# A change to a kernel

A Trainium2 kernel in raw Bass. Each change is traced through the code before it is run; then its result is given, and at the end why.

## The inputs

From the reference program:

~~~python
kernel_name = 'mk_gnn_resnorm_d2_gnn_r8_b892a2'
~~~

The reference program's inputs, by name, type and shape:

~~~text
x: float32 [12500, 32]
src: int32 [200000]
dst: int32 [200000]
edge_attr_3: float32 [200000, 3]
edge_attr_32: float32 [200000, 32]
edge_attr_4: float32 [200000, 4]
edge_weight: float32 [200000]
L0_gnn_W1: float32 [32, 64]
L0_gnn_b1: float32 [64]
L0_gnn_W2: float32 [64, 256]
L0_gnn_b2: float32 [256]
L0_gnn_si_w0: float32 [8, 8]
L0_gnn_si_w1: float32 [8, 8]
L1_gnn_w1: float32 [1, 64]
L1_gnn_b1: float32 [64]
L1_gnn_w2: float32 [64, 384]
L1_gnn_b2: float32 [384]
~~~

## The kernel

This version passes the check below. Parts that the changes do not touch are left out, as marked.

~~~python
from contextlib import ExitStack
from math import pi, sqrt
import numpy as np
import concourse.bass as bass
from concourse import mybir
F32, BF16, I32, U8 = mybir.dt.float32, mybir.dt.bfloat16, mybir.dt.int32, mybir.dt.uint8
ALU = mybir.AluOpType
ACT = mybir.ActivationFunctionType
AX_X = mybir.AxisListType.X
P = 128
N_NODES, N_EDGES = 12500, 200000
MUL, FEAT = 8, 32
HID = 64
TILES = 16
CHUNK = TILES * P
RING = 2
CHUNKS = -(-N_EDGES // (CHUNK * RING)) * RING
ROUNDS = CHUNKS // RING
EDGES = CHUNKS * CHUNK
SETS = 4
SET = CHUNK // SETS
GROUP_TILES = 4
GROUPS = TILES // GROUP_TILES
N_GROUPS = CHUNKS * GROUPS
GROUP = GROUP_TILES * P
BLOCKS = -(-N_NODES // P)
PASSES_ALL = BLOCKS
FAR = float(4 * BLOCKS * P)
SELF_CHUNKS = -(-BLOCKS // 4)
FETCH_PARTS = (48, 40, 40)
FETCH_LOAD = 16
FETCH_EVERY = len(FETCH_PARTS)
FETCH_CHUNKS = RING * FETCH_EVERY
FETCH_ROUNDS = FETCH_CHUNKS // RING
FETCHES = ROUNDS // FETCH_ROUNDS
LN_EPS = 1e-5
PIECES = (slice(0, 25), slice(25, 50), slice(50, 74), slice(74, BLOCKS))
MM = MUL * MUL
W_PATHS, PATHS = (4, 7), (6, 7)
HALF_TILES = (4, 2)
HALVES = tuple(TILES // h for h in HALF_TILES)
PLAN = TILES + 2 * GROUPS
PE_SUMS = (((0, 8),), ((0, 6), (6, 12)))
PE_TILES = (8, 12)
BANKS = (1, 2)
LAST_TILES = -(-(N_EDGES - (CHUNKS - 1) * CHUNK) // GROUP) * GROUP_TILES
LAST_HALVES = tuple(LAST_TILES // h for h in HALF_TILES)
MLP_LOADS = (1, 2)
GEO = (4, 9)
FRAME_TILES = RING * TILES
EARLY_TILES = 1184
FRAME_STEPS = 17
# ... lines 53 to 62 left out
class Steps:
    def __init__(self, eng, sem, base=0):
        self.eng, self.sem, self.base, self.n = eng, sem, base, 0
    def done(self, instruction):
        instruction.then_inc(self.sem, 1)
        self.n += 1
        return self.n
    def need(self, n):
        self.eng.wait_ge(self.sem, self.base + n)
BODY_STEPS, PROLOGUE_STEPS, TAIL_STEPS = (8, 9), (7, 8), (8, 10)
def build(nc, x, x_nodes, x_self, src, dst, dst_rows, sh, feat, rel, dist, identity, w1_0, b1_0, w2_0, si, w1_1, b1_1,
          w2_1, src_fetched, out):
    x1 = nc.dram_tensor("x1_rows", [BLOCKS * P, FEAT], F32).ap()
    frame_dram = nc.dram_tensor("frames", [P, CHUNKS * TILES * GEO[1]], F32).ap()
    fetch_dram = nc.dram_tensor("fetch_offsets", [FETCHES, RING * P], I32).ap()
    off_dram = nc.dram_tensor("window_offsets", [N_GROUPS], I32).ap()
    rem_dram = nc.dram_tensor("window_remainders", [N_GROUPS], F32).ap()
    with ExitStack() as ctx:
        def sb(name, shape, dt=F32):
            return ctx.enter_context(nc.sbuf_tensor(name, shape, dt))
        def psum(name, shape, dt=F32):
            return ctx.enter_context(nc.psum_tensor(name, shape, dt))
        def sem(name):
            return ctx.enter_context(nc.semaphore(name))
        def slots(make):
            return [make(z) for z in range(RING)]
        table = sb("table", [P, BLOCKS + 1, FEAT])
# ... lines 90 to 113 left out
        frame_tmp = sb("frame_tmp", [P, 5, FRAME_TILES])
        dst_i = sb("dst_i", [P, 4 * GROUP], I32)
        dst_t = sb("dst_t", [P, CHUNKS * TILES], I32)
        rem_sb = sb("rem_sb", [P, N_GROUPS])
        si_sb = sb("si_sb", [P, P])
# ... lines 119 to 121 left out
        span = sb("span", [P, 4])
        fetch_index = sb("fetch_index", [1, RING * P], I32)
        fetch_all = sb("fetch_all", [FETCHES, RING * P], I32)
        fetched = slots(lambda z: sb(f"fetched{z}", [P, FEAT]))
        span_max = sb("span_max", [P, 2])
        fits = sb("fits", [P, 1])
        passes_f = sb("passes_f", [P, 1])
        passes_i = sb("passes_i", [P, 1], I32)
        start_i = sb("start_i", [P, 4], I32)
        off_i = sb("off_i", [P, 4], I32)
        rem_i = sb("rem_i", [P, 4], I32)
        rem_f = sb("rem_f", [P, 4])
        src_sb = slots(lambda z: sb(f"src{z}", [P, TILES], I32))
        geo_sb = slots(lambda z: sb(f"geo{z}", [P, TILES * max(GEO)]))
        mlp_sb = slots(lambda z: sb(f"mlp{z}", [P, CHUNK // 2]))
        rows = slots(lambda z: sb(f"rows{z}", [P, TILES, FEAT]))
        hidden = sb("hidden", [P, RING, CHUNK // 2])
        plan_sb = slots(lambda z: sb(f"slot_plan{z}", [P, PLAN]))
        gap = sb("gap", [P, TILES, P], BF16)
        onehot = slots(lambda z: sb(f"onehot{z}", [P, TILES, P], BF16))
        last_part = slots(lambda z: sb(f"last_part{z}", [P, TILES, FEAT], BF16))
        turned_end, paths_end = TILES * 9 * MUL, TILES * PATHS[1] * MUL
        t_a, t_b = (arena[:, a * turned_end:(a + 1) * turned_end] for a in range(2))
        q_sb, sums = ([arena[:, 2 * turned_end + (a * RING + z) * paths_end:2 * turned_end + (a * RING + z + 1) * paths_end]
                       for z in range(RING)] for a in range(2))
        split = slots(lambda z: sb(f"split{z}", [P, GROUPS, 2 * FEAT]))
        msg = slots(lambda z: sb(f"msg{z}", [P, TILES, FEAT]))
        rest = slots(lambda z: sb(f"rest{z}", [P, TILES, FEAT]))
        prod = sb("prod", [P, TILES * PATHS[1] * MM])
        xs = prod[:, 0:SELF_CHUNKS * P].rearrange("p (s c) -> p s c", c=P)
# ... lines 152 to 180 left out
        out_stored = sem("out_stored")
        setup_steps = sem("setup_steps")
        gather_turns = sem("gather_turns")
        dve_turns = sem("dve_turns")
        windows_moved = sem("windows_moved")
        indices_loaded = sem("indices_loaded")
        row_fetched = sem("row_fetched")
        fetch_turns = sem("fetch_turns")
        offsets_scaled = sem("offsets_scaled")
        offsets_stored = sem("offsets_stored")
        class LayerSemaphores:
            def __init__(self, n):
                self.per_chunk = []
                def ring(name, count=1):
                    made = slots(lambda z: sem(f"l{n}_{name}{z}"))
                    self.per_chunk += [(semaphore, count) for semaphore in made]
                    return made
                self.src_loaded = ring("src_loaded", 16)
                self.geo_loaded = ring("geo_loaded", 16)
                self.mlp_loaded = ring("mlp_loaded", 16 * MLP_LOADS[n])
                self.rows_gathered = slots(lambda z: sem(f"l{n}_rows_gathered{z}"))
                self.counts_reset = sem(f"l{n}_counts_reset")
                self.tile_moved = ring("tile_moved", 16)
                self.rows_read = ring("rows_read")
                self.rows_copied = ring("rows_copied")
                self.q_completed = ring("q_completed")
                self.geo_used = ring("geo_used")
                self.geo_copied = ring("geo_copied")
                self.hidden_summed = ring("hidden_summed", 2)
                self.hidden_ready = ring("hidden_ready", 2)
                self.weights_ready = ring("weights_ready", HALVES[n])
                self.weights_used = ring("weights_used", HALVES[n])
                self.products_summed = ring("products_summed", BANKS[n])
                self.sums_copied = ring("sums_copied", BANKS[n])
                self.messages_ready = ring("messages_ready")
                self.rest_ready = ring("rest_ready")
                self.parts_ready = ring("parts_ready")
                self.onehot_ready = ring("onehot_ready")
                self.scattered = ring("scattered")
# ... lines 220 to 224 left out
        layers = [LayerSemaphores(0), LayerSemaphores(1)]
        def upper_row(ap):
            return ap.bitcast(BF16)[:, 1::2]
        def upper(ap):
            return ap.bitcast(BF16)[:, :, 1::2]
        def products(n):
            return prod[:, 0:PE_TILES[n] * PATHS[n] * MM].rearrange("p (i h t c) -> p i h t c", i=MUL, h=2 - n, t=PE_TILES[n])
        def products_oi(n):
            return prod[:, PE_TILES[n] * PATHS[n] * MM:TILES * PATHS[n] * MM].rearrange(
                "p (h t c i) -> p h t c i", i=MUL, h=2 - n, t=TILES - PE_TILES[n])
        def summed_by_dve(n, q):
            return q * HALF_TILES[n] >= PE_TILES[n]
        def sums_by_half(n, z):
            return sums[z][:, 0:TILES * PATHS[n] * MUL].rearrange("p (h t c) -> p h t c", h=2 - n, t=TILES)
        block = ctx.enter_context(nc.Block())
        squares = [prod[:, SELF_CHUNKS * P:SELF_CHUNKS * P + EARLY_TILES * 3].rearrange("p (t c) -> p t c", c=3),
                   hidden[:].rearrange("p z c -> p (z c)")[:, 0:(CHUNKS * TILES - EARLY_TILES) * 3].rearrange(
                       "p (t c) -> p t c", c=3)]
        square_tiles = [slice(0, EARLY_TILES), slice(EARLY_TILES, CHUNKS * TILES)]
        def passes(eng):
            eng.wait_ge(windows_known, 1)
            return eng.value_load(passes_i[0:1, 0:1], min_val=1, max_val=PASSES_ALL)
        def round_of(eng, j, i):
            return eng.snap(j * ROUNDS + (i + 1))
        def next_chunk(z, r):
            return 1 - z, r + z
        @block.sync
        def _(sp):
            sp.dma_start(fetch_all[:], src_fetched).then_inc(loaded["fetch"], 16)
# ... lines 254 to 264 left out
            sp.dma_start(dst_t[:], dst).then_inc(loaded["dst"], 16)
            for s in layers:
                for semaphore, count in s.per_chunk:
                    sp.sem_inc(semaphore, count)
            sp.sem_inc(frames_stored, 16)
            sp.dma_start(rel_sb[:], rel).then_inc(loaded["rel"], 16)
            def load_source(n, z, r, k):
                s = layers[n]
                sp.wait_ge(s.rows_read[z], r)
                sp.dma_start(src_sb[z][:], src[bass.ds(k, 1)].rearrange("k p t -> p (k t)")
                             ).then_inc(s.src_loaded[z], 16)
            def load_mlp(n, z, r, k):
                s = layers[n]
                if n == 0:
                    sp.wait_ge(s.hidden_summed[z], r * 2)
                    sp.dma_start(mlp_sb[z][:, 0:SET], feat[bass.ds(k, 1)].rearrange("k p c -> p (k c)")
                                 ).then_inc(s.mlp_loaded[z], 16)
                else:
                    sp.wait_ge(s.hidden_ready[z], r * 2)
                    for a in range(2):
                        sp.dma_start(mlp_sb[z][a * HID:(a + 1) * HID, :],
                                     dist[bass.ds(k, 1), a, :].broadcast_to([HID, CHUNK // 2])
                                     ).then_inc(s.mlp_loaded[z], 16)
            def fetch_rows(n, a, part):
                rows_as_bytes = (x if n == 0 else x1).bitcast(U8).rearrange("r c -> (r c)")
                row = FEAT * 4
                end = sum(FETCH_PARTS[:part + 1])
                for p in range(end - FETCH_PARTS[part], end, FETCH_LOAD):
                    _, offsets = nc.values_load_multi_w_load_instructions(
                        fetch_index[0:1, a * P + p:a * P + min(p + FETCH_LOAD, end)], engines=(mybir.EngineType.SP,),
                        min_val=0, max_val=(N_NODES - 1) * row,
                        skip_runtime_bounds_check_because="the indices of the edges' sources are rows of the table")
                    for i, offset in enumerate(offsets):
                        sp.dma_start(fetched[a][p + i:p + i + 1, :].bitcast(U8),
                                     rows_as_bytes[bass.ds(offset, row)].unsqueeze(0)).then_inc(row_fetched, 16)
            def move_tile(n, a, r):
                s = layers[n]
                sp.wait_ge(row_fetched, 16 * P)
                sp.sem_clear(row_fetched)
                sp.wait_ge(s.rows_read[a], r)
                sp.wait_ge(s.rows_copied[a], r)
                sp.dma_start(rows[a][:, TILES - 1, :], fetched[a][:]).then_inc(s.tile_moved[a], 16)
            def stream(n, count):
                s = layers[n]
                with sp.Fori(0, count) as j:
                    with sp.Fori(0, FETCHES) as h:
                        f = sp.snap(j * FETCHES + h + 1 + n * (count * FETCHES))
                        r0 = round_of(sp, j, h * FETCH_ROUNDS)
                        sp.dma_start(fetch_index[:], fetch_dram[bass.ds(h, 1), :]).then_inc(indices_loaded, 16)
                        for m in range(FETCH_CHUNKS):
                            z, a = m % RING, m // FETCH_EVERY
                            r = round_of(sp, j, h * FETCH_ROUNDS + m // RING)
                            k = h * FETCH_CHUNKS + m
                            load_source(n, z, r, k)
                            load_mlp(n, z, r, k)
                            if m == 0:
                                for b in range(RING):
                                    sp.wait_ge(s.tile_moved[b], r0 * 16)
                                    sp.sem_inc(s.tile_moved[b], (b + 1) * 16)
                                sp.wait_ge(indices_loaded, f * 16)
                                if n == 1:
                                    sp.wait_ge(x1_stored, len(PIECES) * 16)
                                sp.sem_inc(fetch_turns, 1)
                            if m == FETCH_EVERY + 1:
                                sp.wait_ge(s.tile_moved[0], r * 16)
                                sp.sem_inc(s.tile_moved[0], 16)
                            fetch_rows(n, a, m % FETCH_EVERY)
                            if m % FETCH_EVERY == FETCH_EVERY - 1:
                                move_tile(n, a, r)
                    for z in range(RING):
                        r = round_of(sp, j, ROUNDS - 1)
                        sp.wait_ge(s.tile_moved[z], r * 16)
                        sp.sem_inc(s.tile_moved[z], 16)
                        load_source(n, z, r, (ROUNDS - 1) * RING + z)
                        load_mlp(n, z, r, (ROUNDS - 1) * RING + z)
            sp.wait_ge(offsets_stored, 16)
            count = passes(sp)
            stream(0, count)
            for a, piece in enumerate(PIECES):
                sp.wait_ge(nodes_ready, a + 1)
# ... lines 345 to 356 left out
        def _(pool):
            nc.gpsimd.iota(iota[:], pattern=[[1, P]], base=0, channel_multiplier=0,
                           allow_small_or_imprecise_dtypes=True)
            nc.gpsimd.iota(iota_p[:], pattern=[[0, 1]], base=0, channel_multiplier=1,
                           allow_small_or_imprecise_dtypes=True).then_inc(iota_ready, 1)
            pool.wait_ge(spans_reduced, 1)
            nc.gpsimd.partition_all_reduce(span_max[:, 1:2], span_max[:, 0:1], P,
                                           bass.bass_isa.ReduceOp.max).then_inc(spans_known, 1)
            def gather(n, z, r, tiles=TILES):
                s = layers[n]
                pool.wait_ge(s.rows_read[z], r)
                pool.wait_ge(s.rows_copied[z], r)
                pool.wait_ge(s.src_loaded[z], r * 16 + 16)
                pool.sem_inc(gather_turns, 1)
                table_rows = x if n == 0 else x1
                for t in range(tiles):
                    nc.gpsimd.indirect_dma_start(
                        out=rows[z][:, t, :], out_offset=None, in_=table_rows,
                        in_offset=bass.IndirectOffsetOnAxis(ap=src_sb[z][:, t:t + 1], axis=0),
                    ).then_inc(s.rows_gathered[z], 16)
                if tiles < TILES:
                    pool.inc_swdge_sem([s.rows_gathered[z]], [(TILES - tiles) * 16], mode="add")
            def reset_counts(n, r):
                s = layers[n]
                for z in range(RING):
                    pool.wait_ge(s.rows_read[z], r + 1)
                    pool.wait_ge(s.rows_copied[z], r + 1)
                pool.sem_inc(gather_turns, 1)
                pool.inc_swdge_sem(s.rows_gathered, [ROUNDS * 16 * TILES] * RING, mode="sub")
                pool.sem_inc(s.counts_reset, 1)
            def gather_all(n, count):
                with pool.Fori(0, count) as j:
                    with pool.Fori(0, FETCHES) as h:
                        for m in range(FETCH_CHUNKS):
                            gather(n, m % RING, round_of(pool, j, h * FETCH_ROUNDS + m // RING),
                                   TILES - (1 if m % FETCH_EVERY == FETCH_EVERY - 1 else 0))
                    for z in range(RING):
                        gather(n, z, round_of(pool, j, ROUNDS - 1), LAST_TILES if z == RING - 1 else TILES)
                    reset_counts(n, round_of(pool, j, ROUNDS - 1))
            for s in layers:
                pool.sem_inc(s.counts_reset, 1)
            count = passes(pool)
            gather_all(0, count)
            pool.wait_ge(x1_stored, len(PIECES) * 16)
            gather_all(1, count)
        @block.scalar
        def _(act):
            def spread_windows():
                act.wait_ge(windows_known, 1)
                act.dma_start(rem_dram.rearrange("(r c) -> r c", c=4), rem_f[0:N_GROUPS // 4, :]
                             ).then_inc(windows_stored, 16)
                act.dma_start(off_dram.rearrange("(r c) -> r c", c=4), off_i[0:N_GROUPS // 4, :]
                             ).then_inc(windows_stored, 16)
                act.wait_ge(windows_stored, 32)
                act.dma_start(rem_sb[:], rem_dram.unsqueeze(0).broadcast_to([P, N_GROUPS])).then_inc(loaded["rem"], 16)
                act.dma_start(offs0[:, GROUPS:], off_dram.unsqueeze(0)).then_inc(loaded["offs"], 16)
            def square_lengths():
                act.wait_ge(loaded["rel"], 16)
                for square, ts in zip(squares, square_tiles):
                    nc.scalar.activation(square, rel_sb[:, ts, :], ACT.Square).then_inc(rel_squared, 1)
            def root_lengths():
                act.wait_ge(lengths_squared, 2)
                nc.scalar.activation(lengths[:], lengths[:], ACT.Sqrt).then_inc(lengths_ready, 1)
            def store_frames(i, r):
                act.wait_ge(frames_ready, r)
                act.dma_start(frame_dram[:, bass.ds(i * (FRAME_TILES * GEO[1]), FRAME_TILES * GEO[1])],
                              frame[:].rearrange("p t c -> p (t c)")).then_inc(frames_stored, 16)
# ... lines 424 to 437 left out
            def load_geo(n, k, z, r):
                s = layers[n]
                act.wait_ge(s.geo_copied[z], r)
                if n == 0:
                    act.dma_start(geo_sb[z][:, 0:TILES * GEO[0]], sh[bass.ds(k, 1)].rearrange("k p c -> p (k c)")
                                  ).then_inc(s.geo_loaded[z], 16)
                else:
                    act.dma_start(geo_sb[z][:], frame_dram[:, bass.ds(k * (TILES * GEO[1]), TILES * GEO[1])]
                                  ).then_inc(s.geo_loaded[z], 16)
            def copy_geo(n, z, r):
                s = layers[n]
                act.wait_ge(s.geo_loaded[z], r * 16 + 16)
                act.wait_ge(s.geo_used[z], r)
                nc.scalar.activation(geo_ps[n][z], geo_sb[z][:, 0:TILES * GEO[n]], ACT.Copy).then_inc(s.geo_copied[z], 1)
            def copy_rows(n, i, z, r):
                s = layers[n]
                act.wait_ge(s.weights_used[z], r * HALVES[n])
                act.wait_ge(s.rows_gathered[z], i * (16 * TILES) + 16 * TILES)
                act.wait_ge(s.tile_moved[z], r * 16 + 16)
                s_ = rows[z][:, :, 0:MUL]
                if n == 0:
# ... lines 459 to 464 left out
            def complete_q(z, r):
                s = layers[1]
                q = q_sb[z][:].rearrange("p (t a i) -> p t a i", t=TILES, i=MUL)
                act.wait_ge(s.rows_read[z], r + 1)
                nc.scalar.activation(q[:, :, 1, :], q[:, :, 3, :], ACT.Copy).then_inc(s.q_completed[z], 1)
            def copy_plan(n, k, z, r, steps):
                act.wait_ge(layers[n].windows_split[z], r)
                steps.done(nc.scalar.activation(plan_sb[z][:], plan[:, bass.ds(k, 1), :].rearrange("p k c -> p (k c)"),
                                                ACT.Copy))
            def distances(n, z, r, half, steps):
                s = layers[n]
                if half == 0:
                    steps.need(steps.n)
                    act.wait_ge(s.onehot_ready[1 - z], r + z)
                for t in range(half * TILES // 2, (half + 1) * TILES // 2):
                    ins = nc.scalar.activation(gap[:, t, :], iota[:], ACT.Abs, bias=plan_sb[z][:, t:t + 1])
                steps.done(ins)
            def one_hots(n, z, steps):
                s = layers[n]
                for half in range(2):
                    steps.need(steps.n - 1 + half)
                    t0, t1 = half * TILES // 2, (half + 1) * TILES // 2
                    ins = nc.scalar.activation(onehot[z][:, t0:t1, :], gap[:, t0:t1, :], ACT.Relu, scale=-1.0, bias=1.0)
                ins.then_inc(s.onehot_ready[z], 1)
            def copy_sums(n, z, r, bank):
                s = layers[n]
                a, b = PE_SUMS[n][bank]
                cols = (b - a) * PATHS[n] * MUL
                act.wait_ge(s.products_summed[z], r * BANKS[n] + bank + 1)
                nc.scalar.activation(sums_by_half(n, z)[:, :, a:b, :],
                                     red[:, bank * 512:bank * 512 + cols].rearrange("p (h t c) -> p h t c", h=2 - n, t=b - a),
                                     ACT.Copy).then_inc(s.sums_copied[z], 1)
            def split_windows(n, z, r):
                s = layers[n]
                act.wait_ge(s.scattered[z], r + 1)
                for g in range(GROUPS):
                    for w in range(2):
                        ins = nc.scalar.activation(split[z][:, g, w * FEAT:(w + 1) * FEAT],
                                                   acc[:, g * FEAT:(g + 1) * FEAT], ACT.Identity,
                                                   scale=plan_sb[z][:, TILES + g * 2 + w:TILES + g * 2 + w + 1])
                ins.then_inc(s.windows_split[z], 1)
            def loop(n, count):
# ... lines 507 to 547 left out
                with act.Fori(0, count) as j:
# ... lines 549 to 555 left out
                    for z in range(RING):
                        for half in range(2):
                            hide(n, z, r0, half)
                    act.wait_ge(windows_moved, (0 if n == 0 else count) + j + 1)
                    copy_plan(n, 0, 0, r0, steps)
                    copy_rows(n, 0, 0, r0)
# ... lines 562 to 581 left out
            def squared_nodes(piece):
                return work[:, 0:BLOCKS * FEAT].rearrange("p (b f) -> p b f", f=FEAT)[:, piece, :]
            def square_nodes(n, a):
                act.wait_ge(centered, n * len(PIECES) + a + 1)
                nc.scalar.activation(squared_nodes(PIECES[a]), table[:, PIECES[a], :], ACT.Square).then_inc(squared, 1)
            def root_variances(n, a):
                act.wait_ge(var_ready, n * len(PIECES) + a + 1)
                nc.scalar.activation(node_b[:, PIECES[a]], node_a[:, PIECES[a]], ACT.Sqrt, scale=1.0 / FEAT,
                                     bias=eps[:, 0:1]).then_inc(std_ready, 1)
            def deviations(n):
                square_nodes(n, 0)
                for a in range(1, len(PIECES)):
                    square_nodes(n, a)
                    root_variances(n, a - 1)
                root_variances(n, len(PIECES) - 1)
# ... lines 597 to 607 left out
            deviations(0)
            act.wait_ge(frames_stored, act.snap(count * (16 * ROUNDS) + 16))
            loop(1, count)
            deviations(1)
        @block.tensor
        def _(pe):
# ... lines 614 to 621 left out
            def sum_hidden(n, z, r, half):
                s = layers[n]
                if half == 0:
                    pe.wait_ge(s.mlp_loaded[z], r * 16 + 16)
                    pe.wait_ge(s.hidden_ready[1 - z], (r + z) * 2)
                else:
                    pe.wait_ge(s.hidden_ready[z], r * 2 + 1)
                nc.tensor.matmul(hps[:], w1_sb[:, half, :], mlp_sb[z][:, 0:SET], start=True, stop=True
                                 ).then_inc(s.hidden_summed[z], 1)
            def weigh(n, z, r, halves, first=False):
                s = layers[n]
                H, T = HALVES[n], HALF_TILES[n]
                for q in halves:
                    if q == 0 or q == H // 2:
                        pe.wait_ge(s.hidden_ready[z], r * 2 + (1 if q == 0 else 2))
                    if q >= 2:
                        pe.wait_ge(s.weights_used[z], r * H + (q - 1))
# ... lines 639 to 644 left out
                    C, B = W_PATHS[n] * MM, T // 2
# ... lines 646 to 657 left out
            def sum_products(n, z, r, bank):
                s = layers[n]
                a, b = PE_SUMS[n][bank]
                cols = (b - a) * PATHS[n] * MUL
                pr = products(n)
                pe.wait_ge(s.weights_used[z], r * HALVES[n] + -(-b // HALF_TILES[n]))
                pe.wait_ge(s.sums_copied[1 - z], (r + z) * BANKS[n] - (BANKS[n] - 1 - bank))
                for i in range(MUL):
                    ins = nc.tensor.matmul(red[:, bank * 512:bank * 512 + cols], ident[:], pr[:, i, :, a:b, :],
                                           start=(i == 0), stop=(i == MUL - 1))
                ins.then_inc(s.products_summed[z], 1)
# ... lines 669 to 735 left out
        def _(dve):
            st = Steps(dve, setup_steps)
            def chain(instruction):
                st.need(st.done(instruction))
            def measure():
                for square, ts in zip(squares, square_tiles):
                    dve.wait_ge(rel_squared, 1 if ts.start == 0 else 2)
                    nc.vector.tensor_reduce(lengths[:, ts], square, AX_X, ALU.add).then_inc(lengths_squared, 1)
            ROWS = N_GROUPS // 4
# ... lines 745 to 772 left out
            def split_bias(n):
                C = W_PATHS[n] * MM
# ... lines 775 to 824 left out
            negkey0 = plan0[:, :, 0:TILES]
            def by_chunk(ap):
                return ap.rearrange("p (k t) -> p k t", t=TILES)
            st.done(nc.vector.tensor_scalar(negkey0, by_chunk(target), 0.0, FAR, ALU.is_lt, ALU.mult))
# ... lines 829 to 845 left out
                def then(ins):
                    st.need(st.done(ins))
# ... lines 848 to 870 left out
            flat = table[:].rearrange("p b f -> p (b f)")
            def vec_im(ap):
                return ap.rearrange("p t (i m) -> p t i m", m=3)
            def vec_mi(ap):
                return ap.rearrange("p t (i m) -> p t m i", m=3)
            def q_a(z):
                return q_sb[z][:, 0:TILES * 3 * MUL].rearrange("p (t a i) -> p t a i", t=TILES, a=3)
            def q_b(z):
                return q_sb[z][:, TILES * 3 * MUL:TILES * 6 * MUL].rearrange("p (t m i) -> p t m i", t=TILES, m=3)
            def q_all(z):
                return q_sb[z][:].rearrange("p (t a i) -> p t a i", t=TILES, i=MUL)
            def harmonics(z):
                return geo_ps[0][z].rearrange("p (t c) -> p t c", c=GEO[0])
            def frames(z):
                return geo_ps[1][z].rearrange("p (t f m) -> p t f m", t=TILES, m=3)
            def sums_of(n, z, half=0):
                return sums_by_half(n, z)[:, half].rearrange("p t (a o) -> p t a o", o=MUL)
            def multiply(n, z, r, q):
                s = layers[n]
                T = HALF_TILES[n]
# ... lines 891 to 901 left out
                if n == 0:
# ... lines 903 to 906 left out
                    if q == 0:
                        dve.wait_ge(s.rows_read[z], r + 1)
                        dve.wait_ge(s.rows_copied[z], r + 1)
                    ins = nc.vector.tensor_tensor(
# ... lines 911 to 918 left out
                ins.then_inc(s.weights_used[z], 1)
            def sum_tiles(n, z, r, st, tiles=TILES):
                s = layers[n]
                dve.wait_ge(s.weights_used[z], r * HALVES[n] + tiles // HALF_TILES[n])
                st.done(nc.vector.tensor_reduce(sums_by_half(n, z)[:, :, PE_TILES[n]:tiles, :],
                                                products_oi(n)[:, :, 0:tiles - PE_TILES[n]], AX_X, ALU.add))
            def cut_message(n, z, r):
                s = layers[n]
                dve.wait_ge(s.messages_ready[z], r + 1)
                nc.vector.tensor_tensor(rest[z][:], msg[z][:], upper(msg[z][:]), ALU.subtract).then_inc(s.rest_ready[z], 1)
            def cut_rest(n, z, r):
                s = layers[n]
                dve.wait_ge(s.rest_ready[z], r + 1)
                nc.vector.tensor_tensor(last_part[z][:], rest[z][:], upper(rest[z][:]), ALU.subtract
                                        ).then_inc(s.parts_ready[z], 1)
            def project(n, i, z, r, st):
                s = layers[n]
                dve.wait_ge(s.geo_copied[z], r + 1)
                dve.wait_ge(s.rows_gathered[z], i * (16 * TILES) + 16 * TILES)
                dve.wait_ge(s.tile_moved[z], r * 16 + 16)
                v_ = rows[z][:, :, MUL:FEAT]
                if n == 0:
# ... lines 941 to 949 left out
            def project_sum(n, z):
                s = layers[n]
                if n == 0:
                    ins = nc.vector.tensor_reduce(
                        q_a(z)[:, :, 1, :], t_a[:, 0:TILES * 3 * MUL].rearrange("p (t i m) -> p t i m", t=TILES, m=3),
                        AX_X, ALU.add)
                else:
                    ins = nc.vector.tensor_reduce(
                        q_sb[z][:].rearrange("p (t c) -> p t c", t=TILES)[:, :, 3 * MUL:6 * MUL],
                        t_a[:].rearrange("p (t c m) -> p t c m", t=TILES, m=3), AX_X, ALU.add)
                ins.then_inc(s.rows_read[z], 1)
            def scale_rows(z, st):
                sh0 = harmonics(z)[:, :, 0:1]
                st.done(nc.vector.tensor_tensor(q_a(z)[:, :, 0, :], rows[z][:, :, 0:MUL],
                                                sh0.broadcast_to([P, TILES, MUL]), ALU.mult))
                return st.done(nc.vector.tensor_tensor(q_b(z), vec_mi(rows[z][:, :, MUL:FEAT]),
                                                       sh0.unsqueeze(3).broadcast_to([P, TILES, 3, MUL]), ALU.mult))
            def differ(z, r, st):
                dve.wait_ge(layers[1].rows_read[z], r + 1)
                q = q_all(z)
                return st.done(nc.vector.tensor_tensor(q[:, :, 6, :], q[:, :, 4, :], q[:, :, 5, :], ALU.subtract))
            def add_window(g, cols, z, st):
                if g:
                    st.need(add_window.last)
                window = flat[:, bass.ds(cols[g], 2 * FEAT)]
                add_window.last = st.done(nc.vector.tensor_tensor(window, window, split[z][:, g, :], ALU.add))
            def load_columns(k):
                _, cols = nc.values_load_multi_w_load_instructions(
                    offs[0:1, bass.ds(k * GROUPS, GROUPS)], engines=(mybir.EngineType.DVE,), min_val=0,
                    max_val=(BLOCKS - 1) * FEAT)
                return cols
# ... lines 981 to 1020 left out
            def prologue0(r, st):
                dve.wait_ge(layers[0].geo_copied[1], r + 1)
                projected = project(0, 0, 0, r, st)
                scaled = scale_rows(0, st)
                st.need(projected)
                project_sum(0, 0)
                st.need(scaled)
                for q in range(HALVES[0]):
                    multiply(0, 0, r, q)
                sum_tiles(0, 0, r, st)
            def body1(i, z, r, st, last, tail, cols):
# ... lines 1032 to 1051 left out
                nc.vector.tensor_tensor(
                    turned.rearrange("p t f (o m) -> p t f o m", m=3),
                    msg[z][:, :, MUL:FEAT].rearrange("p t (f o) -> p t f o", f=3).unsqueeze(4)
                    .broadcast_to([P, TILES, 3, MUL, 3]),
                    frames(z).unsqueeze(3).broadcast_to([P, TILES, 3, MUL, 3]), ALU.mult).then_inc(s.geo_used[z], 1)
                if not tail:
                    multiply(1, z1, r1, 3)
# ... lines 1059 to 1081 left out
            def prologue1(r, st):
                dve.wait_ge(layers[1].geo_copied[1], r + 1)
                for z in range(RING):
                    st.need(project(1, 0, z, r, st))
                    project_sum(1, z)
                    st.need(differ(z, r, st))
                for q in range(HALVES[1]):
                    multiply(1, 0, r, q)
                sum_tiles(1, 0, r, st)
            def body(n, i, z, r, st, last, tail, cols):
                (body0, body1)[n](i, z, r, st, last, tail, cols)
            def loop(n, count):
                s = layers[n]
                with dve.Fori(0, count) as j:
                    r0 = round_of(dve, j, 0)
                    st = Steps(dve, s.dve_prologue, j * PROLOGUE_STEPS[n])
                    dve.wait_ge(s.onehot_ready[1], r0)
                    st.done(nc.vector.tensor_scalar(offs[:], offs[:], FEAT, None, ALU.add))
                    st.need(st.done(nc.vector.tensor_scalar(plan[:, :, 0:TILES], plan[:, :, 0:TILES], float(P), None,
# ... lines 1101 to 1134 left out
            def first_windows():
                st.done(nc.vector.tensor_scalar(offs[:], offs0[:], -FEAT, None, ALU.add))
                st.done(nc.vector.tensor_copy(plan[:, :, TILES:PLAN], plan0[:, :, TILES:PLAN]))
                chain(nc.vector.tensor_scalar(plan[:, :, 0:TILES], plan0[:, :, 0:TILES], -float(P), None, ALU.add))
            def center_nodes(a):
                nodes, mean = table[:, PIECES[a], :], node_c[:, PIECES[a]]
                chain(nc.vector.tensor_reduce(node_a[:, PIECES[a]], nodes, AX_X, ALU.add))
                chain(nc.vector.tensor_scalar(mean, node_a[:, PIECES[a]], 1.0 / FEAT, None, ALU.mult))
                nc.vector.tensor_tensor(nodes, nodes, mean.unsqueeze(2).broadcast_to(list(nodes.shape)), ALU.subtract
                                        ).then_inc(centered, 1)
            def add_squares(n, a):
                dve.wait_ge(squared, n * len(PIECES) + a + 1)
                sq_ = work[:, 0:BLOCKS * FEAT].rearrange("p (b f) -> p b f", f=FEAT)[:, PIECES[a], :]
                nc.vector.tensor_reduce(node_a[:, PIECES[a]], sq_, AX_X, ALU.add).then_inc(var_ready, 1)
            def scale_nodes(n, a):
                nodes, inverse = table[:, PIECES[a], :], node_c[:, PIECES[a]]
                dve.wait_ge(std_ready, n * len(PIECES) + a + 1)
                chain(nc.vector.reciprocal(inverse, node_b[:, PIECES[a]]))
                nc.vector.tensor_tensor(nodes, nodes, inverse.unsqueeze(2).broadcast_to(list(nodes.shape)), ALU.mult
                                        ).then_inc(nodes_ready, 1)
            def normalize(n):
                last = len(PIECES) - 1
                center_nodes(0)
                for a in range(1, last + 1):
                    center_nodes(a)
                    add_squares(n, a - 1)
                    if a > 1:
                        scale_nodes(n, a - 2)
                add_squares(n, last)
                scale_nodes(n, last - 1)
                scale_nodes(n, last)
# ... lines 1166 to 1175 left out
_OUT = ((N_NODES, FEAT), "float32")
def kernel(x, src, dst, edge_attr_3, edge_attr_32, edge_attr_4, edge_weight, L0_gnn_W1, L0_gnn_b1, L0_gnn_W2,
           L0_gnn_b2, L0_gnn_si_w0, L0_gnn_si_w1, L1_gnn_w1, L1_gnn_b1, L1_gnn_w2, L1_gnn_b2):
    import concourse.bacc as bacc
    from concourse.bass_utils import run_bass_kernel_spmd
    def padded(a, n, value):
        a = np.asarray(a)
        return np.concatenate([a, np.full((n - a.shape[0], *a.shape[1:]), value, a.dtype)])
    def by_partition(a):
        return np.swapaxes(a.reshape(CHUNKS, TILES, P, *a.shape[1:]), 1, 2)
    def all_by_partition(a):
        return np.swapaxes(by_partition(a), 0, 1).reshape(P, CHUNKS * TILES, *a.shape[1:])
# ... lines 1188 to 1190 left out
    tiles = np.arange(TILES).reshape(SETS // 2, 2, 2, 2).swapaxes(1, 2).ravel()
# ... lines 1192 to 1196 left out
    S = np.zeros((4, FEAT, 4, FEAT), np.float32)
# ... lines 1198 to 1201 left out
    def with_bias(w, b, paths):
        cols = np.concatenate([c.ravel() for c in paths])
        out = np.empty((P, 2, len(cols)), np.float32)
        out[:HID, 0] = out[HID:, 0] = np.asarray(w)[:, cols]
        out[:, 1] = np.asarray(b)[cols]
        return out.reshape(P, 2, len(paths), MM)
    i, o = np.arange(MUL)[:, None], np.arange(MUL)[None, :]
    w000, w011, w101, w110 = (p * MM + i * MUL + o for p in range(4))
    uv = o * MUL + i
    R00, R01, R10 = uv, MM + uv, 2 * MM + uv
    R0, R1, R2 = (3 * MM + uv * 3 + l for l in range(3))
    arrays = {
        "x": x,
        "x_nodes": np.swapaxes(x_pad[:BLOCKS * P].reshape(BLOCKS, P, FEAT), 0, 1),
        "x_self": x_pad.reshape(SELF_CHUNKS, 4, P, FEAT).transpose(1, 3, 0, 2).reshape(P, SELF_CHUNKS, P),
        "src": by_partition(padded(src, EDGES, 0)),
        "src_fetched": padded(src, EDGES, 0).reshape(CHUNKS, TILES, P)[
            FETCH_EVERY - 1:FETCHES * FETCH_CHUNKS:FETCH_EVERY, TILES - 1].reshape(FETCHES, RING * P),
        "dst": all_by_partition(dst_p),
        "dst_rows": dst_p.reshape(N_GROUPS // 4, 4 * GROUP),
        "sh": by_partition(padded(edge_attr_4, EDGES, 0)).reshape(CHUNKS, P, TILES * GEO[0]),
        "feat": np.swapaxes(feat, 2, 3).reshape(CHUNKS, P, SET),
        "rel": all_by_partition(padded(edge_attr_3, EDGES, 1)),
        "dist": padded(edge_weight, EDGES, 0).reshape(CHUNKS, TILES // 2, 2, P).swapaxes(1, 2).reshape(
            CHUNKS, 2, CHUNK // 2),
        "identity": np.eye(P, dtype=np.float32),
        "w1_0": W1.reshape(P, 2, 2 * HID),
        "b1_0": np.concatenate([b1_0, b1_0]),
        "w2_0": with_bias(L0_gnn_W2, L0_gnn_b2, (w000, w110, w011, w101)),
        "si": S.reshape(P, P),
        "w1_1": np.tile(np.asarray(L1_gnn_w1).reshape(HID, 1), (2, 1)),
        "b1_1": np.tile(np.asarray(L1_gnn_b1).reshape(HID, 1), (2, 1)),
# ... lines 1234 to 1237 left out
    for name, a in arrays.items():
        ins[f"in_{name}"] = np.ascontiguousarray(a)
        args[name] = nc.dram_tensor(f"in_{name}", a.shape, mybir.dt.from_np(a.dtype), kind="ExternalInput").ap()
    out = nc.dram_tensor("out_0", _OUT[0], F32, kind="ExternalOutput").ap()
# ... lines 1242 to 1245 left out
~~~

## The check

Each version is built for the chip and then run in the instruction-level simulator with its race detector on. The run must end, and the outputs must be finite and agree with the reference within bounds. A version can fail by a data race, a semaphore race, a deadlock, NaN or inf, wrong values, a read of memory that it has not written, or a refusal by the build. The simulator fills memory that was never written with NaN and refuses most reads of bytes that still belong to an earlier tile.

## Change 1, to the kernel above

~~~diff
--- before.py
+++ after.py
@@ -27,12 +27,14 @@
 PASSES_ALL = BLOCKS
 FAR = float(4 * BLOCKS * P)
 SELF_CHUNKS = -(-BLOCKS // 4)
-FETCH_PARTS = (48, 40, 40)
-FETCH_LOAD = 16
+FETCH_PARTS = (43, 43, 42)
+FETCH_LOAD = 15
 FETCH_EVERY = len(FETCH_PARTS)
 FETCH_CHUNKS = RING * FETCH_EVERY
 FETCH_ROUNDS = FETCH_CHUNKS // RING
 FETCHES = ROUNDS // FETCH_ROUNDS
+FETCH_PAIRS = FETCHES // 2
+SRC_GROUPS = FETCHES + 1
 LN_EPS = 1e-5
 PIECES = (slice(0, 25), slice(25, 50), slice(50, 74), slice(74, BLOCKS))
 MM = MUL * MUL
@@ -131,7 +133,7 @@
         off_i = sb("off_i", [P, 4], I32)
         rem_i = sb("rem_i", [P, 4], I32)
         rem_f = sb("rem_f", [P, 4])
-        src_sb = slots(lambda z: sb(f"src{z}", [P, TILES], I32))
+        src_sb = slots(lambda b: sb(f"src{b}", [P, FETCH_CHUNKS * TILES], I32))
         geo_sb = slots(lambda z: sb(f"geo{z}", [P, TILES * max(GEO)]))
         mlp_sb = slots(lambda z: sb(f"mlp{z}", [P, CHUNK // 2]))
         rows = slots(lambda z: sb(f"rows{z}", [P, TILES, FEAT]))
@@ -184,7 +186,7 @@
         dve_turns = sem("dve_turns")
         windows_moved = sem("windows_moved")
         indices_loaded = sem("indices_loaded")
-        row_fetched = sem("row_fetched")
+        row_fetched = slots(lambda a: sem(f"row_fetched{a}"))
         fetch_turns = sem("fetch_turns")
         offsets_scaled = sem("offsets_scaled")
         offsets_stored = sem("offsets_stored")
@@ -195,7 +197,7 @@
                     made = slots(lambda z: sem(f"l{n}_{name}{z}"))
                     self.per_chunk += [(semaphore, count) for semaphore in made]
                     return made
-                self.src_loaded = ring("src_loaded", 16)
+                self.src_loaded = slots(lambda b: sem(f"l{n}_src_loaded{b}"))
                 self.geo_loaded = ring("geo_loaded", 16)
                 self.mlp_loaded = ring("mlp_loaded", 16 * MLP_LOADS[n])
                 self.rows_gathered = slots(lambda z: sem(f"l{n}_rows_gathered{z}"))
@@ -244,6 +246,8 @@
         def passes(eng):
             eng.wait_ge(windows_known, 1)
             return eng.value_load(passes_i[0:1, 0:1], min_val=1, max_val=PASSES_ALL)
+        def src_loads(eng, j, pair, b):
+            return eng.snap(j * (FETCH_PAIRS + 1 - b) + (pair + 1))
         def round_of(eng, j, i):
             return eng.snap(j * ROUNDS + (i + 1))
         def next_chunk(z, r):
@@ -268,11 +272,9 @@
                     sp.sem_inc(semaphore, count)
             sp.sem_inc(frames_stored, 16)
             sp.dma_start(rel_sb[:], rel).then_inc(loaded["rel"], 16)
-            def load_source(n, z, r, k):
-                s = layers[n]
-                sp.wait_ge(s.rows_read[z], r)
-                sp.dma_start(src_sb[z][:], src[bass.ds(k, 1)].rearrange("k p t -> p (k t)")
-                             ).then_inc(s.src_loaded[z], 16)
+            def load_source(n, b, group):
+                sp.dma_start(src_sb[b][:], src[bass.ds(group, 1)].rearrange("g p t -> p (g t)")
+                             ).then_inc(layers[n].src_loaded[b], 16)
             def load_mlp(n, z, r, k):
                 s = layers[n]
                 if n == 0:
@@ -296,18 +298,18 @@
                         skip_runtime_bounds_check_because="the indices of the edges' sources are rows of the table")
                     for i, offset in enumerate(offsets):
                         sp.dma_start(fetched[a][p + i:p + i + 1, :].bitcast(U8),
-                                     rows_as_bytes[bass.ds(offset, row)].unsqueeze(0)).then_inc(row_fetched, 16)
+                                     rows_as_bytes[bass.ds(offset, row)].unsqueeze(0)).then_inc(row_fetched[a], 16)
             def move_tile(n, a, r):
                 s = layers[n]
-                sp.wait_ge(row_fetched, 16 * P)
-                sp.sem_clear(row_fetched)
+                sp.wait_ge(row_fetched[a], 16 * P)
+                sp.sem_clear(row_fetched[a])
                 sp.wait_ge(s.rows_read[a], r)
                 sp.wait_ge(s.rows_copied[a], r)
                 sp.dma_start(rows[a][:, TILES - 1, :], fetched[a][:]).then_inc(s.tile_moved[a], 16)
             def stream(n, count):
                 s = layers[n]
                 with sp.Fori(0, count) as j:
-                    with sp.Fori(0, FETCHES) as h:
+                    def group(h, b):
                         f = sp.snap(j * FETCHES + h + 1 + n * (count * FETCHES))
                         r0 = round_of(sp, j, h * FETCH_ROUNDS)
                         sp.dma_start(fetch_index[:], fetch_dram[bass.ds(h, 1), :]).then_inc(indices_loaded, 16)
@@ -315,27 +317,35 @@
                             z, a = m % RING, m // FETCH_EVERY
                             r = round_of(sp, j, h * FETCH_ROUNDS + m // RING)
                             k = h * FETCH_CHUNKS + m
-                            load_source(n, z, r, k)
                             load_mlp(n, z, r, k)
+                            if m == FETCH_CHUNKS - 1:
+                                sp.wait_ge(s.rows_read[RING - 1], r0)
+                                load_source(n, 1 - b, h + 1)
                             if m == 0:
-                                for b in range(RING):
-                                    sp.wait_ge(s.tile_moved[b], r0 * 16)
-                                    sp.sem_inc(s.tile_moved[b], (b + 1) * 16)
+                                for c in range(RING):
+                                    sp.wait_ge(s.tile_moved[c], r0 * 16)
+                                    sp.sem_inc(s.tile_moved[c], (c + 1) * 16)
                                 sp.wait_ge(indices_loaded, f * 16)
                                 if n == 1:
                                     sp.wait_ge(x1_stored, len(PIECES) * 16)
                                 sp.sem_inc(fetch_turns, 1)
+                            if m == FETCH_EVERY:
+                                move_tile(n, 0, round_of(sp, j, h * FETCH_ROUNDS + (FETCH_EVERY - 1) // RING))
                             if m == FETCH_EVERY + 1:
                                 sp.wait_ge(s.tile_moved[0], r * 16)
                                 sp.sem_inc(s.tile_moved[0], 16)
                             fetch_rows(n, a, m % FETCH_EVERY)
-                            if m % FETCH_EVERY == FETCH_EVERY - 1:
-                                move_tile(n, a, r)
+                        move_tile(n, 1, r)
+                    for z in range(RING):
+                        sp.wait_ge(s.rows_read[z], round_of(sp, j, 0))
+                    load_source(n, 0, 0)
+                    with sp.Fori(0, FETCH_PAIRS) as pair:
+                        group(pair * 2, 0)
+                        group(pair * 2 + 1, 1)
                     for z in range(RING):
                         r = round_of(sp, j, ROUNDS - 1)
                         sp.wait_ge(s.tile_moved[z], r * 16)
                         sp.sem_inc(s.tile_moved[z], 16)
-                        load_source(n, z, r, (ROUNDS - 1) * RING + z)
                         load_mlp(n, z, r, (ROUNDS - 1) * RING + z)
             sp.wait_ge(offsets_stored, 16)
             count = passes(sp)
@@ -362,17 +372,18 @@
             pool.wait_ge(spans_reduced, 1)
             nc.gpsimd.partition_all_reduce(span_max[:, 1:2], span_max[:, 0:1], P,
                                            bass.bass_isa.ReduceOp.max).then_inc(spans_known, 1)
-            def gather(n, z, r, tiles=TILES):
+            def gather(n, z, r, m, b, loads, tiles=TILES):
                 s = layers[n]
                 pool.wait_ge(s.rows_read[z], r)
                 pool.wait_ge(s.rows_copied[z], r)
-                pool.wait_ge(s.src_loaded[z], r * 16 + 16)
+                if m == 0:
+                    pool.wait_ge(s.src_loaded[b], loads * 16)
                 pool.sem_inc(gather_turns, 1)
                 table_rows = x if n == 0 else x1
                 for t in range(tiles):
                     nc.gpsimd.indirect_dma_start(
                         out=rows[z][:, t, :], out_offset=None, in_=table_rows,
-                        in_offset=bass.IndirectOffsetOnAxis(ap=src_sb[z][:, t:t + 1], axis=0),
+                        in_offset=bass.IndirectOffsetOnAxis(ap=src_sb[b][:, m * TILES + t:m * TILES + t + 1], axis=0),
                     ).then_inc(s.rows_gathered[z], 16)
                 if tiles < TILES:
                     pool.inc_swdge_sem([s.rows_gathered[z]], [(TILES - tiles) * 16], mode="add")
@@ -386,12 +397,15 @@
                 pool.sem_inc(s.counts_reset, 1)
             def gather_all(n, count):
                 with pool.Fori(0, count) as j:
-                    with pool.Fori(0, FETCHES) as h:
-                        for m in range(FETCH_CHUNKS):
-                            gather(n, m % RING, round_of(pool, j, h * FETCH_ROUNDS + m // RING),
-                                   TILES - (1 if m % FETCH_EVERY == FETCH_EVERY - 1 else 0))
+                    with pool.Fori(0, FETCH_PAIRS) as pair:
+                        for b in range(2):
+                            for m in range(FETCH_CHUNKS):
+                                i = pair * (2 * FETCH_ROUNDS) + (b * FETCH_ROUNDS + m // RING)
+                                gather(n, m % RING, round_of(pool, j, i), m, b, src_loads(pool, j, pair, b),
+                                       TILES - (1 if m % FETCH_EVERY == FETCH_EVERY - 1 else 0))
                     for z in range(RING):
-                        gather(n, z, round_of(pool, j, ROUNDS - 1), LAST_TILES if z == RING - 1 else TILES)
+                        gather(n, z, round_of(pool, j, ROUNDS - 1), z, 0, src_loads(pool, j, FETCH_PAIRS, 0),
+                               LAST_TILES if z == RING - 1 else TILES)
                     reset_counts(n, round_of(pool, j, ROUNDS - 1))
             for s in layers:
                 pool.sem_inc(s.counts_reset, 1)
@@ -1214,7 +1228,7 @@
         "x": x,
         "x_nodes": np.swapaxes(x_pad[:BLOCKS * P].reshape(BLOCKS, P, FEAT), 0, 1),
         "x_self": x_pad.reshape(SELF_CHUNKS, 4, P, FEAT).transpose(1, 3, 0, 2).reshape(P, SELF_CHUNKS, P),
-        "src": by_partition(padded(src, EDGES, 0)),
+        "src": padded(src, SRC_GROUPS * FETCH_CHUNKS * CHUNK, 0).reshape(SRC_GROUPS, FETCH_CHUNKS * TILES, P).swapaxes(1, 2),
         "src_fetched": padded(src, EDGES, 0).reshape(CHUNKS, TILES, P)[
             FETCH_EVERY - 1:FETCHES * FETCH_CHUNKS:FETCH_EVERY, TILES - 1].reshape(FETCHES, RING * P),
         "dst": all_by_partition(dst_p),
~~~

### Trace

1. The hunks in order.
- Constants: `FETCH_PARTS` (43, 43, 42), `FETCH_LOAD` 15; new `FETCH_PAIRS`, `SRC_GROUPS`.
- `src_sb`: two [128, 96] I32 buffers, selected by group parity rather than chunk parity.
- `row_fetched`: two semaphores.
- `src_loaded`: leaves `per_chunk`, so it loses its initial 16.
- `src_loads`: new count of loads.
- `load_source`: loads a group of six chunks and contains no wait.
- `fetch_rows`, `move_tile`: use `row_fetched[a]`.
- `stream`: body becomes `group(h, b)`, two per trip; `move_tile(n, 0, ...)` goes to m = 3; source loads go to the pass start and m = 5.
- `gather`, `gather_all`: wait on `src_loaded[b]` at m = 0, column m*16+t, loop over pairs.
- Host `src`: [17, 128, 96].

2. Constants. 200000/4096 rounds up to 49, so CHUNKS = 98, ROUNDS = 49, FETCH_CHUNKS = 6, FETCH_ROUNDS = 3, FETCHES = 16, FETCH_PAIRS = 8, SRC_GROUPS = 17. 16 groups cover chunks 0 to 95; group 16 holds 96 and 97. 17*6*2048 = 208896 indices, above 200000, so `padded` is legal. FETCHES is even, so no group is lost by pairing.

3. Are the indices the same? Old: chunk k, tile t, partition p is edge k*2048 + t*128 + p. New: group g, row m*16+t of 96, partition p is edge (6g+m)*2048 + t*128 + p. With k = 6g+m these agree. `src[bass.ds(group, 1)].rearrange("g p t -> p (g t)")` is [128, 96], the shape of `src_sb[b]`. The largest group is h+1 = 16, inside 17. Columns reach 95.

4. The fetch parts. Part 0: p = 0, 15, 30 with 15, 15, 13 values; part 1: 43, 58, 73 with 15, 15, 13; part 2: 86, 101, 116 with 15, 15, 12. Sum 128, each row once, so `row_fetched[a]` reaches 16*128 = 2048.

5. Does the load count match the wait? Per pass buffer 0 gets group 0 at the start, then group h+1 from each odd h: 1, 3, ..., 15, eight more, nine in all. Buffer 1 gets one from each even h, eight. `src_loads` has j*9 + pair+1 for b = 0 and j*8 + pair+1 for b = 1. First trip: 16 and 16, with no initial increment, as required. Middle, j = 0, pair 4: group 8 is the fifth load of buffer 0, wait 80. The tail uses pair = 8: ninth load, group 16, wait 144. At j = 1, pair 0: wait 160, the tenth. They match.

6. Can a source buffer be overwritten while gathers still read it? At m = 5 of group h the code waits `s.rows_read[RING - 1], r0`, with r0 = j*49+3h+1. `rows_read` starts at 1 and rises once per round, so this means round 3h-1 of slot 1 has been read: chunk 6h-1, the last of group h-1, the old content of buffer 1-b. `project` waits `rows_gathered[z]` for the full count before each read. For slot 0, the vector engine made its waits for earlier chunks before, in its stream; `body0` and `body1` are partly left out, but prologue and ring counts give that order. So every gather of the old group has completed. For h = 0, r0 = j*49+1 covers the whole earlier pass.

7. Pass start: both `rows_read[z]` must reach j*49+1, so chunks 96 and 97 have been read before group 0 overwrites buffer 0. In layer 1, j = 0, that wait is met at once by layer 1's initial 1. The order then comes from `sp.wait_ge(nodes_ready, a + 1)` between the streams: the nodes are finished after layer 0's last messages.

8. May two loads of one buffer fill one wait of `src_loaded[b]`? The next load of that buffer follows step 6's wait, which rests on gathers that Pool issued after its own wait. So one load is in flight per semaphore. For m above 0 no wait is made, but Pool already waited at m = 0 and all six chunks came in one DMA. That closes it; the Trainium skill's warning that a count shared by two DMAs in flight can fill early does not apply.

9. `row_fetched[0]`: increments at m = 0..2, wait 2048 and clear at m = 3 before `fetch_rows(n, 1, 0)`. The next increments come in the next group, behind the clear on the same queue. `row_fetched[1]`: m = 3..5, then the closing `move_tile(n, 1, r)`, where `r` is the last loop value. The full count means all data landed, as the Trainium skill's DMA page states.

10. `fetched[0]` is rewritten in the next group; its move was awaited at m = 4 by `tile_moved[0]` >= r*16, r = 3h+3. Count: 3h+1, +1 by `sem_inc`, +1 by the move = 3h+3. It fits. `fetched[1]` is rewritten from m = 3; the m = 0 wait of the next group for r0*16 on c = 1 covers the move (3h+1+2+1 = 3h+4).

11. The removed waits: the old `load_source` waited `rows_read[z]` for every chunk. Did something else rest on them? `load_mlp` has its own wait on `hidden_summed` or `hidden_ready`; `move_tile` waits `rows_read` and `rows_copied`; Pool's `gather` waits both. The `sem_inc` of `tile_moved` follows a wait for its earlier value, so increments stay in sequence and any earlier consumer wait is already met.

12. Deadlock by the late move? `load_mlp` at m = 3 needs the hidden layer of chunk 6h+1. The ring preloads chunks 0 and 1, so that work falls before chunk 6h+2 is needed, and tiles for 6h and 6h+1 were released at m = 0. The move stands before `load_mlp` of m = 4, whose slot awaits chunk 6h+2. `load_source` at m = 5 awaits chunk 6h-1 only. Pool's group h+1 needs that load, and nothing before m = 5 needs group h+1. No cycle appears in the printed waits; `hide` and the bodies are partly left out.

13. `fetch_index` is reloaded after the earlier group's register loads on the same engine; `indices_loaded` waits f*16 with f = j*16+h+1+n*count*16, one per group. Rounds on Pool: pair*6 + b*3 + m//2 is 3h + m//2. The tail gathers use columns 0..27 of buffer 0.

14. Space: 2*(384-64) = 640 bytes more per partition, small. One semaphore more. Register use: more snapped values on SP and Pool, while each load takes 15 rather than 16; the Trainium skill does not give a register limit, so a build refusal remains a small risk.

15. Weighing: no fault found. The riskiest access is the m = 5 overwrite of `src_sb[1 - b]`, closed by `sp.wait_ge(s.rows_read[RING - 1], r0)`. The forecast is a pass, with a register refusal or an unseen body order as residual risks.

Verdict before the run: it passes the check (chance of passing: 80 in 100).

### Result

The version passed the check.

## Why change 1 passed

A near version failed with a data race:

~~~text
RaceCondition: Single-core race (core 0)
WRITE(src0) without proper synchronization with prior op READ(src0) that updates l0_rows_gathered1 to 272, but this WRITE only waited on l0_rows_gathered1 >= 256. The current op is SDMA packets on HWDGE queue of SP (qSPDynamicHW) engines 0,1,2,3,4,5,6,7,8,9,10,11,12,13,14,15 (#237 on engine 0).
Prior Instruction I-4109 :  PL DMACopy out=[dt.float32@rows1_set:[[512, 128], [1, 32]]] in=[dt.float32@in_x_set:[[32, 12500], [1, 32]], dt.int32@src0_set+48:[[96, 128], [1, 1]], R[Pool_last_index_4107]] queue=qPoolDynamic mode=Copy oob_is_err=True cce_op=AluOpType.bypass single_packet=False ant_dge_precooked=False  update:S[l0_rows_gathered1]+=16
[cut]
~~~

From that version to this one:

~~~diff
--- before.py
+++ after.py
@@ -323,7 +323,7 @@
                                 load_source(n, 1 - b, h + 1)
                             if m == 0:
-                                for b in range(RING):
-                                    sp.wait_ge(s.tile_moved[b], r0 * 16)
-                                    sp.sem_inc(s.tile_moved[b], (b + 1) * 16)
+                                for c in range(RING):
+                                    sp.wait_ge(s.tile_moved[c], r0 * 16)
+                                    sp.sem_inc(s.tile_moved[c], (c + 1) * 16)
                                 sp.wait_ge(indices_loaded, f * 16)
                                 if n == 1:
~~~

The weak place is the load at m = 5, `load_source(n, 1 - b, h + 1)`. It must hit the buffer that the current group is not gathering from, so `b` must still be the argument of `group(h, b)`. At m = 0 a loop over RING runs in the same Python function. Written `for c in range(RING)`, it leaves `b` alone.

In the near version that loop used `b`, which is 1 afterwards in every group, so `1 - b` was always 0. In group 0 the load then overwrote `src0`, still in use. The message fits: the read at `src0_set+48` is column 3*16 + 0, so m = 3, t = 0, into `rows1`. Chunk 1 brings `l0_rows_gathered1` to 256, and this gather, the 17th, makes 272. The write had waited for 256 only.

With `b` intact, the target holds group h-1, and `sp.wait_ge(s.rows_read[RING - 1], r0)` covers its last chunk, 6h-1. That wait never covers the current group. The deciding rule, that an overwrite needs an ordering behind every earlier read, is the message's; the rebinding is plain Python in the code. The near version would also never load buffer 1, leaving Pool's wait on `src_loaded[1]` unmet (not run).

On a chip. No chip run of this version is shown, and a pass in the simulator leaves that open.

The trace in hindsight. The forecast was right. Step 6 decided it: the load into `1 - b` is safe because chunk 6h-1 was read. Its round count holds, and so do the load totals of step 5 (nine and eight per pass, waits 80, 144 and 160) and the `tile_moved` sums of step 10. Steps 5 and 6 take `b` as unchanged between m = 0 and m = 5 and never name the renamed loop, the one line that makes this so. Steps 6, 7 and 12 lean on partly left-out bodies and on lines after `nodes_ready`. The pass settles, for the simulator, the register doubt of step 14 and the deadlock doubt of step 12.

To carry over. When a loop body becomes a Python function whose parameter selects a buffer, check that no inner loop rebinds that name before its last use; the wait may be right for one buffer and cover nothing on the other.
